# A change to a kernel

A Trainium2 kernel in raw Bass. Each change is traced through the code before it is run; then its result is given, and at the end why.

## The inputs

The reference program's inputs, by name, type and shape:

~~~text
L0_attn_x: float32 [1, 2048, 512]
L0_attn_Wq: float32 [512, 512]
L0_attn_Wk: float32 [128, 512]
L0_attn_Wv: float32 [128, 512]
L0_attn_Wo: float32 [512, 512]
L0_ffn_router_w: float32 [512, 64]
L0_ffn_router_bias: float32 [64]
L0_ffn_wg: float32 [64, 512, 128]
L0_ffn_wu: float32 [64, 512, 128]
L0_ffn_wd: float32 [64, 128, 512]
L0_ffn_swg: float32 [2, 512, 512]
L0_ffn_swu: float32 [2, 512, 512]
L0_ffn_swd: float32 [2, 512, 512]
L0_c: float32 [1, 512]
L0_wmod: float32 [512, 3072]
~~~

## The kernel

This version passes the check below. Parts that the changes do not touch are left out, as marked.

~~~python
from contextlib import ExitStack
import concourse.bass as bass
from concourse import mybir
F32 = mybir.dt.float32
BF16 = mybir.dt.bfloat16
I32 = mybir.dt.int32
U32 = mybir.dt.uint32
ALU = mybir.AluOpType
ACT = mybir.ActivationFunctionType
AX = mybir.AxisListType
P = 128
T, C = 2048, 512
NT = T // P
KC = C // P
HS, NH, NKV = 32, 16, 4
HPG = NH // NKV
SINK = 4
WT = 3
E, F, TOPK = 64, 128, 4
SH, HC = 2, 4
MAXT = 128
SLOTS = MAXT * P
# ... lines 23 to 28 stand in the diff
class Chain:
    def __init__(self, eng, sem, base=0):
        self.eng, self.sem, self.base, self.n = eng, sem, base, 0
    def step(self, ins):
        ins.then_inc(self.sem, 1)
        self.n += 1
    def last(self):
        self.eng.wait_ge(self.sem, self.base + self.n)
def wait(eng, sem, value):
    if not (isinstance(value, int) and value <= 0):
        eng.wait_ge(sem, value)
def hold(eng, g):
    eng.sem_inc(g["s_held"][eng.engine.name], 1)
def rsqrt(dve, ch, out, var, tmp):
# ... lines 43 to 48 left out
    for _ in range(3):
# ... lines 50 to 59 left out
def build_kernel(nc, x, Wq, Wk, Wv, Wo, router_w, router_bias, wg, wu, wd, swg, swu, swd, cvec, wmod, out):
    stack = ExitStack()
    with stack:
        def sb(name, shape, dt=F32, ctx=stack):
            return ctx.enter_context(nc.sbuf_tensor(name, shape, dt))
        def ps(name, shape, dt=F32, ctx=stack):
            return ctx.enter_context(nc.psum_tensor(name, shape, dt))
        def sem(name):
            return stack.enter_context(nc.semaphore(name))
        x_t = x.rearrange("b (t p) c -> p (b t) c", p=P)
# ... lines 70 to 72 left out
        slot_x = nc.dram_tensor("slot_x", [SLOTS + AHEAD_SLOTS, C], F32, kind="Internal").ap()
        slot_y = nc.dram_tensor("slot_y", [SLOTS, C], F32, kind="Internal").ap()
        X = sb("X", [P, NT, C])
        ident = sb("ident", [P, P])
        ones = sb("ones", [P, P])
        ga_row = sb("ga_row", [P, C])
        gb_row = sb("gb_row", [P, C])
        cb1_row = sb("cb1_row", [P, C])
        sb_row = sb("sb_row", [P, C])
        LG = sb("LG", [P, NT, E])
        EIDX = sb("EIDX", [P, NT, 8])
        GATE = sb("GATE", [P, NT, TOPK])
        POSI = sb("POSI", [P, NT, TOPK], I32)
        tile_expert = nc.dram_tensor("tile_expert", [1, P], I32, kind="Internal").ap()
        eid_row = sb("eid_row", [1, P], I32)
        end_row = sb("end_row", [1, E], I32)
        pairs = sb("pairs", [1, 1], I32)
        s_tile_expert = sem("s_tile_expert")
        s_held = {"DVE": sem("s_held_dve"), "Pool": sem("s_held_pool")}
# ... lines 92 to 97 stand in the diff
            A = lambda name, shape, dt=F32: sb(name, shape, dt, attn)
            WoT = A("WoT", [P, KC, C])
            V = A("V", [P, NT, P])
            Q4 = A("Q4", [P, NH, T], BF16)
# ... lines 102 to 107 stand in the diff
                attention(nc, mid, sb, ps, sem, locals())
        with ExitStack() as tail:
            dispatch(nc, tail, sb, ps, sem, locals())
        with ExitStack() as tail:
            shared_experts(nc, tail, sb, ps, sem, locals())
        with ExitStack() as tail:
            routed_experts(nc, tail, sb, ps, sem, locals())
        with ExitStack() as tail:
# ... lines 116 to 371 stand in the diff
    yT = B("yT", [P, NKV, P])
    t1 = B("t1", [P, C])
    xh = B("xh2", [P, C])
    h2 = B("h2", [P, C])
    h2t = B("h2t", [P, KC, P])
    stats = B("stats2", [P, 6])
    mv = B("mv2", [P, 2])
    rstd = B("rstd2", [P, 1])
    rt = B("rt2", [P, 2])
    v8 = B("v8", [P, 8])
    i8 = B("i8", [P, 8], U32)
    lgb = B("lgb", [P, E])
    psS = [ps(f"psS{i}", [P, C], F32, ctx) for i in range(2)]
    psT = [ps(f"psTa{i}", [P, C], F32, ctx) for i in range(2)]
    psO = ps("psO", [P, C], F32, ctx)
    psA = ps("psA", [P, C], F32, ctx)
    psX = ps("psX", [P, C], F32, ctx)
    psL = ps("psL", [P, E], F32, ctx)
    (s_mask, s_vs, s_vcur, s_scores, s_masked, s_exp, s_turned, s_copied_a, s_copied_d, s_sinkw, s_sinkt, s_sinkc,
     s_rb, s_pv, s_yu, s_y, s_part, s_proj, s_res, s_x1, s_st, s_xh, s_scaled, s_h2, s_h2w, s_h2t, s_h2c, s_h2tw,
# ... lines 392 to 400 left out
    def ahead(qt, n, by):
        qt, n = qt + (n + by) // NH, (n + by) % NH
        return None if isinstance(qt, int) and qt >= NT else (qt, n)
    def sweep(eng, slot):
        for qt in range(WT):
            for n in range(NH):
                slot(qt, n)
        with eng.Fori(WT, NT - 1) as qt:
            for n in range(NH):
                slot(qt, n)
        for qt in range(NT - 1, NT + 2):
            for n in range(NH):
# ... lines 413 to 426 stand in the diff
                sp.dma_start(g["h2t_cols"][bass.ds(i, 1)].rearrange("a p k n -> p (a k) n"), h2t[:]).then_inc(s_h2tw, 16)
            sp.wait_ge(s_h2w, 16 * NT)
# ... lines 429 to 434 stand in the diff
            def keep(m, lo, n, base, step, mult):
                pool.affine_select(out=mask[:, m, lo:lo + n], in_=mask[:, m, lo:lo + n], compare_op=ALU.is_ge,
                                   fill=-NEG, base=base, pattern=[[step, n]], channel_multiplier=mult).then_inc(s_mask, 1)
            keep(0, 0, P, 0, -1, 1)
# ... lines 439 to 445 left out
            def slot(qt, n):
                j, u = n % HPG, n // HPG
                if n == 2 and tile_in(qt, 0):
# ... lines 449 to 451 left out
                    pool.tensor_copy(Vc[:, 0:w], V[:, bass.ds(qt - (w - 1), w)]).then_inc(s_vcur, 1)
                if j == 3 and tile_in(qt, 0) and shape_of(qt)[3]:
                    G, i = qt * U + u, (qt - SINK_FROM) * U + u
                    wait(pool, s_exp, (G + 1) * HPG)
# ... lines 456 to 458 left out
                    pool.tensor_copy(skP[:, u % 2].rearrange("p (j s) -> p j s", j=HPG),
                                     S[:, b:b + HPG, KW:SW]).then_inc(s_sinkw, 1)
                if n == 8 and tile_in(qt, 1):
                    Xr = X[:, bass.ds(qt - 1, 1)].rearrange("p a c -> p (a c)")
                    wait(pool, s_res, qt)
                    pool.tensor_tensor(Xr, Xr, t1[:], ALU.add).then_inc(s_x1, 1)
                if n == 15 and tile_in(qt, 1):
                    wait(pool, s_xh, qt)
                    pool.tensor_tensor(xh[:], xh[:], g["cb1_row"][:], ALU.mult).then_inc(s_scaled, 1)
# ... lines 468 to 470 left out
                    pool.tensor_tensor(h2[:], xh[:], g["sb_row"][:], ALU.add).then_inc(s_h2, 1)
            sweep(pool, slot)
        @block.tensor
        def _(pe):
# ... lines 475 to 483 left out
            def turn(qt, n):
                wait(pe, s_exp, qt * NH + n + 1)
                wait(pe, (s_copied_a, s_copied_d)[n % 2], qt * (NH // 2) + n // 2)
                for k in range(shape_of(qt)[0] // P):
                    ins = pe.transpose(psT[n % 2][:, k * P:(k + 1) * P], S[:, n % 8, k * P:(k + 1) * P], ident[:])
                ins.then_inc(s_turned, 1)
            def sinks_turn(qt, u):
                if shape_of(qt)[3]:
                    wait(pe, s_sinkw, (qt - SINK_FROM) * U + u + 1)
                    wait(pe, s_y, qt * U + u)
                    pe.transpose(psO[0:HPG * SINK, 2 * P:3 * P], skP[:, u % 2], ident[:]).then_inc(s_sinkt, 1)
            def products(qt, u):
# ... lines 496 to 506 left out
                if sinks:
                    if isinstance(qt, int) and qt == SINK_FROM and u == 0:
                        wait(pe, s_vs, 1 + 16 * HPG)
                    pe.matmul(psO[:, 0:P], Vs[:, u, :], skT[:], start=True, stop=False, skip_group_check=True)
                for k in range(W // P):
                    for j in range(HPG):
                        ins = pe.matmul(psO[j * HS:(j + 1) * HS, 0:P], Vc[:, k, u * HS:(u + 1) * HS],
                                        PT[:, u % 2, j, k * P:(k + 1) * P], start=(k == 0 and not sinks),
                                        stop=(k == W // P - 1), skip_group_check=True)
                ins.then_inc(s_pv, 1)
            def project(qt, u):
                wait(pe, s_y, qt * U + u + 1)
                if u == 0:
                    wait(pe, s_res, qt)
                ins = pe.matmul(psA[:], yT[:, u, :], WoT[:, u, :], start=(u == 0), stop=(u == U - 1))
                ins.then_inc(s_part, 1)
            def slot(qt, n):
# ... lines 524 to 529 stand in the diff
                if j == 0 and tile_in(qt, back):
                    sinks_turn(qt - back, v)
                if j == 1 and tile_in(qt, back):
# ... lines 533 to 536 left out
                if n == 2 and tile_in(qt, 2):
                    wait(pe, s_h2, qt - 1)
                    wait(pe, s_h2c, qt - 2)
                    for k in range(KC):
                        ins = pe.transpose(psX[:, k * P:(k + 1) * P], h2[:, k::KC], ident[:])
                    ins.then_inc(s_h2t, 1)
                if n == 7 and tile_in(qt, 2):
                    wait(pe, s_h2c, qt - 1)
                    wait(pe, s_lgread, qt - 2)
# ... lines 546 to 551 stand in the diff
        @block.scalar
        def _(act):
            def exps(qt, n):
                W, k0, m, sinks = shape_of(qt)
                wait(act, s_masked, qt * NH + n + 1)
                wait(act, s_rb, qt * U + n // HPG - 1)
                w = SW if sinks else W
                act.activation(S[:, n % 8, 0:w], S[:, n % 8, 0:w], ACT.Exp, bias=nm[:, n % 8:n % 8 + 1], scale=-1.0,
                               accum_out=den[:, n % 8:n % 8 + 1]).then_inc(s_exp, 1)
            def copy(qt, n):
                W = shape_of(qt)[0]
                wait(act, s_turned, qt * NH + n + 1)
                wait(act, s_pv, qt * U + n // HPG - 1)
                act.activation(PT[:, (n // HPG) % 2, n % HPG, 0:W], psT[0][:, 0:W], ACT.Copy).then_inc(s_copied_a, 1)
            def slot(qt, n):
# ... lines 567 to 572 left out
                if j == 2 and tile_in(qt, back):
# ... lines 574 to 576 left out
                    act.activation(yU[:, v % 2, :], psO[:, 0:P], ACT.Copy).then_inc(s_yu, 1)
                if n == 4 and tile_in(qt, 2):
# ... lines 579 to 581 left out
                    act.activation(h2t[:].rearrange("p k n -> p (k n)"), psX[:], ACT.Copy).then_inc(s_h2c, 1)
# ... lines 583 to 586 left out
        def _(dve):
# ... lines 588 to 604 left out
            def step(ins):
                ins.then_inc(s_st, 1)
# ... lines 607 to 646 left out
                    dve.tensor_tensor(lgb[:], lg, g["rbias"][:], ALU.add).then_inc(s_top, 1)
# ... lines 648 to 689 left out
                    dve.tensor_tensor(t1[:], psA[:], g["ga_row"][:], ALU.mult).then_inc(s_res, 1)
# ... lines 691 to 699 left out
def dispatch(nc, ctx, sb, ps, sem, g):
    LG, EIDX, GATE, POSI = (g[k] for k in ("LG", "EIDX", "GATE", "POSI"))
    B = lambda name, shape, dt=F32: sb(name, shape, dt, ctx)
# ... lines 703 to 706 left out
    before = B("before", [P, P])
# ... lines 708 to 715 left out
    base = B("base", [P, E])
# ... lines 717 to 725 left out
    psC = ps("psC", [P, E], F32, ctx)
    s_iota, s_bef, s_cnt, s_rank, s_d, s_lk, s_ek, s_eid, s_slots = (
        sem("d_" + n) for n in ("iota", "bef", "cnt", "rank", "d", "lk", "ek", "eid", "slots"))
    s_row = [sem(f"d_row{i}") for i in range(2)]
    s_sent = [sem(f"d_sent{i}") for i in range(2)]
    with nc.Block() as block:
        @block.gpsimd
        def _(pool):
            pool.iota(iota_i[:], pattern=[[1, E]], base=0, channel_multiplier=0).then_inc(s_iota, 1)
            pool.iota(iota_pi[:], pattern=[[0, 1]], base=0, channel_multiplier=1).then_inc(s_iota, 1)
            pool.memset(before[:], 1.0).then_inc(s_bef, 1)
# ... lines 737 to 742 stand in the diff
                pool.wait_ge(s_row[b], 16 * (t // 2 + 1))
                for k in range(TOPK):
                    pool.indirect_dma_start(out=g["slot_x"], out_offset=bass.IndirectOffsetOnAxis(ap=POSI[:, t, k:k + 1], axis=0),
# ... lines 746 to 748 left out
        @block.sync
        def _(sp):
            for t in range(NT):
                b = t % 2
                if t >= 2:
                    sp.wait_ge(s_sent[b], 16 * TOPK * (t // 2))
                sp.dma_start(HR[:, b, :], g["h2_rows"][t]).then_inc(s_row[b], 16)
        @block.scalar
        def _(act):
            act.wait_ge(s_lk, 1)
            act.activation(lk[:], lk[:], ACT.Exp).then_inc(s_ek, 1)
            act.wait_ge(s_eid, 1)
            act.dma_start(g["tile_expert"].rearrange("a p -> p a"), eid_i[:]).then_inc(g["s_tile_expert"], 16)
            act.wait_ge(g["s_tile_expert"], 16)
            act.dma_start(g["eid_row"][:], g["tile_expert"]).then_inc(g["s_tile_expert"], 16)
            act.wait_ge(g["s_tile_expert"], 32)
        @block.tensor
        def _(pe):
            pe.wait_ge(s_cnt, 1)
            pe.wait_ge(s_bef, 2)
            pe.matmul(psC[:], g["ones"][:], MP[:, NT, :], start=True, stop=True).then_inc(s_rank, 1)
            for h in range(2):
                t = slice(h * NT // 2, (h + 1) * NT // 2)
                pe.matmul(psR[h][:], before[:], M[:, t, :], start=True, stop=False)
                pe.matmul(psR[h][:], g["ones"][:], MP[:, t, :], start=False, stop=True).then_inc(s_rank, 1)
        @block.vector
        def _(dve):
# ... lines 776 to 841 left out
def shared_experts(nc, ctx, sb, ps, sem, g):
    X = g["X"]
    B = lambda name, shape, dt=F32: sb(name, shape, dt, ctx)
    GT = 4
# ... lines 846 to 860 left out
    with nc.Block() as block:
        @block.sync
        def _(sp):
            sp.dma_start(WG[:], g["swg"].rearrange("s (p k) h -> p s k h", k=KC)).then_inc(s_w[0], 16)
            sp.dma_start(WU[:], g["swu"].rearrange("s (p k) h -> p s k h", k=KC)).then_inc(s_w[1], 16)
            sp.dma_start(WD[:], g["swd"].rearrange("s (c p) n -> p s c n", p=P)).then_inc(s_w[2], 16)
            for n in range(NG):
                if n >= 2:
                    sp.wait_ge(s_up, NCH * (n - 1))
                for t in range(GT):
                    sp.dma_start(HT[:, n % 2, t], g["h2t_cols"][n * GT + t]).then_inc(s_ht[n % 2], 16)
        @block.tensor
        def _(pe):
# ... lines 874 to 900 left out
        def _(act):
            for i in range(NG * NCH):
                act.wait_ge(s_gate, i + 1)
                if i >= 2:
                    act.wait_ge(s_hid, i - 1)
                act.activation(sg[:, i % 2], psG[i % 2][:], ACT.Silu).then_inc(s_silu, 1)
        @block.vector
        def _(dve):
# ... lines 909 to 921 left out
                    dve.tensor_tensor(tmp[:, i % 2], psY[i % 2][:], g["gb_row"][:], ALU.mult).then_inc(s_add, 1)
        @block.gpsimd
        def _(pool):
            for i in range(NT):
                pool.wait_ge(s_add, i + 1)
                pool.tensor_tensor(X[:, i], X[:, i], tmp[:, i % 2], ALU.add).then_inc(s_t, 1)
def routed_experts(nc, ctx, sb, ps, sem, g):
    B = lambda name, shape, dt=F32: sb(name, shape, dt, ctx)
    RING = 8
    ident = g["ident"]
# ... lines 932 to 937 left out
    hT = B("rhT", [P, 2, P])
# ... lines 939 to 948 left out
    s_wready, s_tr, s_xt, s_gu, s_silu, s_h, s_ht, s_hc, s_down, s_y = (
# ... lines 950 to 953 left out
    def sweep(eng, step, drain):
# ... lines 955 to 968 left out
    with nc.Block() as block:
        @block.gpsimd
        def _(pool):
# ... lines 972 to 1000 left out
        def _(sp):
# ... lines 1002 to 1007 left out
            def step(h, b):
                t = h * 2 + b
                load(t + 2, b)
                if not (isinstance(h, int) and h == 0):
                    store(t - 2, b)
# ... lines 1013 to 1027 left out
        def _(pe):
            def expert(t):
                return pe.value_load(g["eid_row"][0:1, bass.ds(t, 1)], min_val=0, max_val=E - 1)
            def rows(h, t, b):
                pe.wait_ge(s_x[b], 16 * (h + 1))
                wait(pe, s_xt, t - 1)
                for k in range(KC):
                    ins = pe.transpose(psX[b][:, k * P:(k + 1) * P], XT[:, b, k::KC], ident[:])
                ins.then_inc(s_tr, 1)
# ... lines 1037 to 1054 left out
            def step(h, b):
                t = h * 2 + b
                e1 = None if isinstance(h, int) and t == 0 else expert(t - 1)
                e2 = None if isinstance(h, int) and h == 0 else expert(t - 2)
                rows(h, t, b)
                if e2 is not None:
                    hidden(t - 2, b)
                if e1 is not None:
                    gate_up(t - 1, 1 - b, e1)
                if e2 is not None:
                    down(t - 2, b, e2)
# ... lines 1066 to 1075 left out
        def _(act):
            def rows(t, b):
                act.wait_ge(s_tr, t + 1)
                wait(act, s_gu, t - 1)
                act.activation(xT[:, b].rearrange("p k n -> p (k n)"), psX[b][:], ACT.Copy).then_inc(s_xt, 1)
# ... lines 1081 to 1084 left out
            def step(h, b):
                t = h * 2 + b
                rows(t, b)
                if not (isinstance(h, int) and t == 0):
                    silu(t - 1, 1 - b)
# ... lines 1090 to 1093 left out
        def _(dve):
            def mult(t, b):
# ... lines 1096 to 1105 left out
                dve.tensor_tensor(Y[:, b], psY[b][:], g["gb_row"][:], ALU.mult).then_inc(s_y, 1)
            def step(h, b):
                t = h * 2 + b
                if not (isinstance(h, int) and h == 0):
                    hidden(t - 2, b)
                if not (isinstance(h, int) and t == 0):
                    mult(t - 1, 1 - b)
                if not (isinstance(h, int) and h == 0):
                    output(h, t - 2, b)
# ... lines 1115 to 1122 left out
def combine(nc, ctx, sb, ps, sem, g):
    X, GATE, POSI = (g[k] for k in ("X", "GATE", "POSI"))
    B = lambda name, shape, dt=F32: sb(name, shape, dt, ctx)
# ... lines 1126 to 1128 left out
    s_c, s_sum, s_out = (sem("c_" + n) for n in ("c", "sum", "out"))
    with nc.Block() as block:
        @block.gpsimd
        def _(pool):
            for t in range(NT):
                b = t % NB
                wait(pool, s_sum, t - NB + 1)
                for k in range(TOPK):
                    pool.indirect_dma_start(out=YR[:, b, k, :], out_offset=None, in_=g["slot_y"],
                                            in_offset=bass.IndirectOffsetOnAxis(ap=POSI[:, t, k:k + 1], axis=0)).then_inc(s_rows[b], 16)
        @block.vector
        def _(dve):
# ... lines 1141 to 1153 left out
        def _(sp):
            for t in range(NT):
                sp.wait_ge(s_sum, t + 1)
                sp.dma_start(g["out_t"][:, t], X[:, t]).then_inc(s_out, 16)
            sp.wait_ge(s_out, 16 * NT)
# ... lines 1159 to 1172 left out
    for i, (shape, dtype) in enumerate(_OUTS):
# ... lines 1174 to 1179 left out
~~~

## The check

Each version is built for the chip and then run in the instruction-level simulator with its race detector on. The run must end, and the outputs must be finite and agree with the reference within bounds. A version can fail by a data race, a semaphore race, a deadlock, NaN or inf, wrong values, a read of memory that it has not written, or a refusal by the build. The simulator fills memory that was never written with NaN and refuses most reads of bytes that still belong to an earlier tile. The race detector takes semaphore waits and drains, with what follows from them, as order. Queue order serves between TensorE's matmuls and transposes, except in the row-tile case below; on another engine it does not order a compute instruction's write after an earlier compute instruction's read, whatever the distance. It also counts as data races, when nothing orders them, two engines on one PSUM bank and 32-partition quadrant, reads included; two matmuls from different row tiles of one tiling mode into one bank and quadrant; and two Pool instructions in which different Q7 cores both read or both write the same 16 partitions, the cores being counted from each operand's start partition. A wait on an engine's compute instruction covers its earlier compute instructions. Most reads of SBUF or PSUM bytes last written under another tensor's name are refused, padding included.

## Change 1, to the kernel above

~~~diff
--- before.py
+++ after.py
@@ -23,6 +23,8 @@
 AHEAD_SLOTS = 2 * P
 EPS = 1e-5
 NEG = -1e30
+GROUPS = 4
+GT = T // GROUPS
 SCALE = HS ** -0.5
 KW = WT * P
 SW = KW + SINK
@@ -92,6 +94,7 @@
         s_ident = sem("s_ident")
         s_in = [sem(f"s_in{i}") for i in range(10)]
         s_zero = sem("s_zero")
+        s_stacked = [sem(f"s_stacked{i}") for i in range(GROUPS)]
         s_slots_zeroed = sem("s_slots_zeroed")
         attn = ExitStack()
         with attn:
@@ -102,6 +105,8 @@
             K4 = A("K4", [P, NKV, T], BF16)
             rw = A("rw", [P, KC, E])
             rbias = A("rbias", [P, E])
+            QT = A("QT", [P, GROUPS, 2, NKV, GT], BF16)
+            KT = A("KT", [P, GROUPS, 2, GT], BF16)
             with ExitStack() as pro:
                 prologue(nc, pro, sb, ps, sem, locals())
             with ExitStack() as mid:
@@ -116,256 +121,271 @@
             combine(nc, tail, sb, ps, sem, locals())
 def prologue(nc, ctx, sb, ps, sem, g):
     X, V, Q4, K4, WoT = (g[k] for k in ("X", "V", "Q4", "K4", "WoT"))
+    QT, KT = g["QT"], g["KT"]
     ident, ones = g["ident"], g["ones"]
     s_in = g["s_in"]
     B = lambda name, shape, dt=F32: sb(name, shape, dt, ctx)
-    QT = B("QT", [P, 2, NKV, T], BF16)
-    KT = B("KT", [P, 2, T], BF16)
-    room = Q4[:].rearrange("p h t -> p (h t)").bitcast(F32)
-    WqT = room[:, 11264:13312].rearrange("p (k o) -> p k o", k=KC)
-    WkvT = room[:, 13312:14336].rearrange("p (s k o) -> p s k o", s=2, k=KC)
+    WqT = B("WqT", [P, KC, C])
+    WkvT = B("WkvT", [P, 2, KC, P])
+    xh = B("xh", [P, 2, C])
+    hT = B("hT", [P, 2, KC, P])
     cT = B("cT", [P, KC])
     sc = B("sc", [P, KC])
-    scb = room[:, 14336:14848].rearrange("p (k m) -> p k m", k=KC)
     sa_col = B("sa_col", [P, KC])
     ca1_col = B("ca1_col", [P, KC])
-    gtmp = room[:, 14848:15872].rearrange("p (s c) -> p s c", s=2)
     stats = B("stats", [P, NT, 6])
     mv = B("mv", [P, NT, 2])
     rstd = B("rstd", [P, NT])
     rt = B("rt", [P, 2, NT])
-    xh = room[:, 0:1024].rearrange("p (s c) -> p s c", s=2)
-    hT = room[:, 1024:2048].rearrange("p (s k n) -> p s k n", s=2, k=KC)
-    s_c, s_sc, s_scb, s_mod, s_modc, s_wt, s_wtc, s_dve = (
-        sem(n) for n in ("s_c", "s_sc", "s_scb", "s_mod", "s_modc", "s_wt", "s_wtc", "s_pdve"))
+    room = Q4[:].rearrange("p h t -> p (h t)").bitcast(F32)
+    wm = room[:, 0:6 * KC * C].rearrange("p (r k s n) -> p r k s n", r=3, k=KC, s=2)
+    Wqo = room[:, 6 * KC * C:8 * KC * C].rearrange("p (s o c) -> p s o c", s=2, o=KC)
+    room = K4[:].rearrange("p h t -> p (h t)").bitcast(F32)
+    Wkv = room[:, 0:2 * C].rearrange("p (s c) -> p s c", s=2)
+    scb = room[:, 2 * C:3 * C].rearrange("p (k m) -> p k m", k=KC)
+    gtmp = room[:, 3 * C:5 * C].rearrange("p (s c) -> p s c", s=2)
+    s_c, s_sc, s_scb, s_mod, s_modc, s_wt, s_wtc, s_dve, s_xh, s_tr, s_hT, s_q, s_k, s_v, s_hi, s_lo, s_vc, s_ln = (
+        sem("p_" + n) for n in ("c", "sc", "scb", "mod", "modc", "wt", "wtc", "dve", "xh", "tr", "hT", "q", "k", "v",
+                                "hi", "lo", "vc", "ln"))
+    s_wm = [sem(f"p_wm{i}") for i in range(3)]
+    psT = [ps(f"psT{i}", [P, KC, P], F32, ctx) for i in range(2)]
+    psQ = [ps(f"psQ{i}", [P, KC, P], F32, ctx) for i in range(2)]
+    psK = [ps(f"psK{i}", [P, C], F32, ctx) for i in range(2)]
+    psV = [ps(f"psV{i}", [P, C], F32, ctx) for i in range(2)]
+    psW = psT + psQ
     wmod_v = g["wmod"].rearrange("(p k) n -> p k n", k=KC)
-    SECT = 6
-    with ExitStack() as w:
-        wm = room[:, 0:4096].rearrange("p (k s n) -> p k s n", k=KC, s=2)
-        Wqo = room[:, 4096:8192].rearrange("p (s o c) -> p s o c", s=2, o=KC)
-        Wkv = room[:, 8192:9216].rearrange("p (s c) -> p s c", s=2)
-        zeros = room[:, 9216:11264]
-        psW = [ps(f"psW{i}", [P, C], F32, w) for i in range(8)]
-        s_wm = [sem(f"s_wm{i}") for i in range(3)]
-        with nc.Block() as block:
-            @block.sync
-            def _(sp):
-                sp.dma_start(cT[:], g["cvec"].rearrange("b (p k) -> (b p) k", k=KC)).then_inc(s_c, 16)
-                sp.dma_start(wm, wmod_v[:, :, 0:2 * C].rearrange("p k (s n) -> p k s n", s=2)).then_inc(s_wm[0], 16)
-                sp.dma_start(Wqo[:, 0], g["Wq"].rearrange("(o p) c -> p o c", p=P)).then_inc(s_in[0], 16)
-                sp.dma_start(Wkv[:, 0], g["Wk"]).then_inc(s_in[1], 16)
-                sp.dma_start(Wkv[:, 1], g["Wv"]).then_inc(s_in[2], 16)
-                for i in range(4):
-                    sp.dma_start(X[:, 4 * i:4 * i + 4], g["x_t"][:, 4 * i:4 * i + 4]).then_inc(s_in[3 + i], 16)
-                sp.dma_start(Wqo[:, 1], g["Wo"].rearrange("(o p) c -> p o c", p=P)).then_inc(s_in[7], 16)
-                sp.dma_start(g["rw"][:], g["router_w"].rearrange("(p k) e -> p k e", k=KC)).then_inc(s_in[8], 16)
-                sp.dma_start(g["rbias"][:], g["router_bias"].rearrange("(a e) -> a e", a=1).broadcast_to([P, E])).then_inc(s_in[9], 16)
-                for r in range(1, 3):
-                    sp.wait_ge(s_mod, 2 * r)
-                    sp.dma_start(wm, wmod_v[:, :, 2 * r * C:(2 * r + 2) * C].rearrange("p k (s n) -> p k s n", s=2)).then_inc(s_wm[r], 16)
-            @block.gpsimd
-            def _(pool):
-                pool.memset(ident[:], 0.0).then_inc(g["s_ident"], 1)
-                pool.memset(ones[:], 1.0).then_inc(g["s_ident"], 1)
-                pool.wait_ge(g["s_ident"], 2)
-                pool.affine_select(out=ident[:], in_=ident[:], compare_op=ALU.not_equal, fill=1.0, base=0,
-                                   pattern=[[-1, P]], channel_multiplier=1).then_inc(g["s_ident"], 1)
-                pool.memset(zeros, 0.0).then_inc(g["s_zero"], 1)
-                pool.wait_ge(g["s_zero"], 1)
-                slots = g["slot_x"].rearrange("(n p r) c -> n p (r c)", p=P, r=2)
-                for n in range((SLOTS + AHEAD_SLOTS) // (2 * P)):
-                    pool.dma_start(slots[n], zeros[:, 0:2 * C]).then_inc(g["s_slots_zeroed"], 16)
-                pool.wait_ge(g["s_slots_zeroed"], 16 * ((SLOTS + AHEAD_SLOTS) // (2 * P)))
-            @block.scalar
-            def _(act):
-                act.wait_ge(s_c, 16)
-                act.activation(sc[:], cT[:], ACT.Silu).then_inc(s_sc, 1)
-                for n in range(10):
-                    act.wait_ge(s_wt, n + 1)
-                    if n < 4:
-                        dst = WqT[:, n]
-                    elif n < 6:
-                        dst = WkvT[:, n - 4].rearrange("p k o -> p (k o)")
-                    else:
-                        dst = WoT[:, n - 6]
-                    act.activation(dst, psW[n % 4][:], ACT.Copy).then_inc(s_wtc, 1)
-            @block.vector
-            def _(dve):
-                ch = Chain(dve, s_dve)
-                dve.wait_ge(s_sc, 1)
+    TURNS, MODS = 2 * KC + 2, 6
+    XQ = NT // 4
+    def parts(dst, h, b, part):
+        tok = bass.ds(h % (XQ // 2) * (2 * P) + b * P, P)
+        if dst is KT:
+            return dst[:, bass.ds(h // (XQ // 2), 1), part, tok].rearrange("p a n -> p (a n)")
+        return dst[:, bass.ds(h // (XQ // 2), 1), part, :, tok].rearrange("p a g n -> p (a g) n")
+    def sweep(eng, tile):
+        for i in range(2):
+            tile(0, i, i)
+        with eng.Fori(1, NT // 2 - 1) as h:
+            for b in range(2):
+                tile(h, h * 2 + b, b)
+        for i in range(NT - 2, NT):
+            tile(NT // 2 - 1, i, i % 2)
+    with nc.Block() as block:
+        @block.sync
+        def _(sp):
+            def mod_sections(r):
+                sp.dma_start(wm[:, r], wmod_v[:, :, 2 * r * C:(2 * r + 2) * C].rearrange("p k (s n) -> p k s n", s=2)).then_inc(s_wm[r], 16)
+            sp.dma_start(cT[:], g["cvec"].rearrange("b (p k) -> (b p) k", k=KC)).then_inc(s_c, 16)
+            sp.dma_start(Wqo[:, 0], g["Wq"].rearrange("(o p) c -> p o c", p=P)).then_inc(s_in[0], 16)
+            sp.dma_start(Wkv[:, 0], g["Wk"]).then_inc(s_in[1], 16)
+            sp.dma_start(Wkv[:, 1], g["Wv"]).then_inc(s_in[2], 16)
+            for i in range(4):
+                sp.dma_start(X[:, XQ * i:XQ * (i + 1)], g["x_t"][:, XQ * i:XQ * (i + 1)]).then_inc(s_in[3 + i], 16)
+                if i == 0:
+                    mod_sections(0)
+            mod_sections(1)
+            mod_sections(2)
+            sp.dma_start(Wqo[:, 1], g["Wo"].rearrange("(o p) c -> p o c", p=P)).then_inc(s_in[7], 16)
+            sp.dma_start(g["rw"][:], g["router_w"].rearrange("(p k) e -> p k e", k=KC)).then_inc(s_in[8], 16)
+            sp.dma_start(g["rbias"][:], g["router_bias"].rearrange("(a e) -> a e", a=1).broadcast_to([P, E])).then_inc(s_in[9], 16)
+            sp.wait_ge(s_wtc, TURNS)
+            sp.wait_ge(s_modc, MODS)
+            for q in range(GROUPS - 1):
+                sp.wait_ge(s_lo, 2 * XQ * (q + 1))
+                stack_group(sp, g, q)
+        @block.gpsimd
+        def _(pool):
+            pool.memset(ident[:], 0.0).then_inc(g["s_ident"], 1)
+            pool.memset(ones[:], 1.0).then_inc(g["s_ident"], 1)
+            pool.wait_ge(g["s_ident"], 2)
+            pool.affine_select(out=ident[:], in_=ident[:], compare_op=ALU.not_equal, fill=1.0, base=0,
+                               pattern=[[-1, P]], channel_multiplier=1).then_inc(g["s_ident"], 1)
+        @block.scalar
+        def _(act):
+            act.wait_ge(s_c, 16)
+            act.activation(sc[:], cT[:], ACT.Silu).then_inc(s_sc, 1)
+            for n in range(TURNS):
+                act.wait_ge(s_wt, n + 1)
+                if n < KC:
+                    dst = WqT[:, n]
+                elif n < KC + 2:
+                    dst = WkvT[:, n - KC].rearrange("p k o -> p (k o)")
+                else:
+                    dst = WoT[:, n - KC - 2]
+                act.activation(dst, psW[n % 4][:].rearrange("p k n -> p (k n)"), ACT.Copy).then_inc(s_wtc, 1)
+            def modulated(i, b):
+                act.wait_ge(s_tr, i + 1)
+                wait(act, s_v, i - 1)
+                if isinstance(i, int) and i == 0:
+                    act.wait_ge(s_modc, 2)
                 for k in range(KC):
-                    dve.tensor_copy(scb[:, k, :], sc[:, k:k + 1].broadcast_to([P, P])).then_inc(s_scb, 1)
-                dve.wait_ge(s_mod, 1)
-                dve.tensor_copy(sa_col[:], psW[4][:, 0:KC]).then_inc(s_modc, 1)
-                dve.wait_ge(s_mod, 2)
-                dve.tensor_scalar(ca1_col[:], psW[5][:, 0:KC], 1.0, None, ALU.add).then_inc(s_modc, 1)
-                def floored(dst, src, sem_value):
-                    dve.wait_ge(s_mod, sem_value)
-                    ch.step(dve.tensor_scalar(gtmp[:, 0], src, -1.0, 0.25, ALU.mult, ALU.max))
-                    ch.last()
-                    ch.step(dve.scalar_tensor_tensor(out=gtmp[:, 0], in0=src, scalar=0.25, in1=gtmp[:, 0],
-                                                     op0=ALU.max, op1=ALU.max))
-                    ch.step(dve.tensor_scalar(gtmp[:, 1], src, 0.0, 2.0, ALU.is_ge, ALU.mult))
-                    ch.last()
-                    dve.scalar_tensor_tensor(out=dst, in0=gtmp[:, 1], scalar=-1.0, in1=gtmp[:, 0],
-                                             op0=ALU.add, op1=ALU.mult).then_inc(s_modc, 1)
-                floored(g["ga_row"][:], psW[6][:], 3)
-                dve.wait_ge(s_mod, 4)
-                dve.tensor_copy(g["sb_row"][:], psW[7][:]).then_inc(s_modc, 1)
-                dve.wait_ge(s_mod, 5)
-                dve.tensor_scalar(g["cb1_row"][:], psW[4][:], 1.0, None, ALU.add).then_inc(s_modc, 1)
-                dve.wait_ge(s_modc, 3)
-                floored(g["gb_row"][:], psW[5][:], 6)
-            @block.tensor
-            def _(pe):
-                def columns(s, bank):
-                    for c in range(KC):
-                        for k in range(KC):
-                            ins = pe.matmul(bank[:, c:c + 1], wm[:, k, s, c::KC], sc[:, k:k + 1],
-                                            start=(k == 0), stop=(k == KC - 1))
-                    ins.then_inc(s_mod, 1)
-                def rows(s, bank):
+                    ins = act.activation(hT[:, b, k, :], psT[b][:, k, :], ACT.Identity,
+                                         bias=sa_col[:, k:k + 1], scale=ca1_col[:, k:k + 1])
+                ins.then_inc(s_hT, 1)
+            def tile(h, i, b):
+                q_hi, k_hi = parts(QT, h, b, 0), parts(KT, h, b, 0)
+                if not isinstance(i, int) or i + 1 < NT:
+                    modulated(i + 1, 1 - b)
+                act.wait_ge(s_q, i + 1)
+                act.activation(q_hi, psQ[b][:], ACT.Copy, scale=-SCALE).then_inc(s_hi, 1)
+                act.wait_ge(s_k, i + 1)
+                act.activation(k_hi, psK[b][:, 0:P], ACT.Copy).then_inc(s_hi, 1)
+                act.wait_ge(s_v, i + 1)
+                act.activation(V[:, bass.ds(i, 1)].rearrange("p a c -> p (a c)"), psV[b][:, 0:P],
+                               ACT.Copy).then_inc(s_vc, 1)
+            modulated(0, 0)
+            sweep(act, tile)
+        @block.vector
+        def _(dve):
+            ch = Chain(dve, s_dve)
+            dve.wait_ge(s_sc, 1)
+            for k in range(KC):
+                dve.tensor_copy(scb[:, k, :], sc[:, k:k + 1].broadcast_to([P, P])).then_inc(s_scb, 1)
+            ln = Chain(dve, s_ln)
+            for i in range(NT):
+                if i % XQ == 0:
+                    dve.wait_ge(s_in[3 + i // XQ], 16)
+                ln.step(dve.bn_stats(stats[:, i], X[:, i]))
+                if i == XQ - 1:
+                    dve.wait_ge(s_mod, 1)
+                    dve.tensor_copy(sa_col[:], psK[0][:, 0:KC]).then_inc(s_modc, 1)
+                    dve.wait_ge(s_mod, 2)
+                    dve.tensor_scalar(ca1_col[:], psK[1][:, 0:KC], 1.0, None, ALU.add).then_inc(s_modc, 1)
+            ln.last()
+            for i in range(NT):
+                ln.step(dve.bn_aggr(mv[:, i], stats[:, i]))
+            ln.last()
+            rsqrt(dve, ln, rstd[:], mv[:, :, 1:2].rearrange("p t a -> p (t a)"), (rt[:, 0], rt[:, 1]))
+            def norm(i, b):
+                wait(dve, s_tr, i - 1)
+                dve.tensor_scalar(xh[:, b], X[:, bass.ds(i, 1)].rearrange("p a c -> p (a c)"),
+                                  mv[:, bass.ds(i, 1), 0:1].rearrange("p a b -> p (a b)"), rstd[:, bass.ds(i, 1)],
+                                  ALU.subtract, ALU.mult).then_inc(s_xh, 1)
+            def tile(h, i, b):
+                if not isinstance(i, int) or i + 2 < NT:
+                    norm(i + 2, b)
+                dve.wait_ge(s_hi, 2 * i + 1)
+                dve.scalar_tensor_tensor(out=parts(QT, h, b, 1), in0=psQ[b][:], scalar=-SCALE, in1=parts(QT, h, b, 0),
+                                         op0=ALU.mult, op1=ALU.subtract).then_inc(s_lo, 1)
+                dve.wait_ge(s_hi, 2 * i + 2)
+                dve.scalar_tensor_tensor(out=parts(KT, h, b, 1), in0=psK[b][:, 0:P], scalar=1.0, in1=parts(KT, h, b, 0),
+                                         op0=ALU.mult, op1=ALU.subtract).then_inc(s_lo, 1)
+            def floored(dst, src, sem_value):
+                dve.wait_ge(s_mod, sem_value)
+                ch.step(dve.tensor_scalar(gtmp[:, 0], src, -1.0, 0.25, ALU.mult, ALU.max))
+                ch.last()
+                ch.step(dve.scalar_tensor_tensor(out=gtmp[:, 0], in0=src, scalar=0.25, in1=gtmp[:, 0],
+                                                 op0=ALU.max, op1=ALU.max))
+                ch.step(dve.tensor_scalar(gtmp[:, 1], src, 0.0, 2.0, ALU.is_ge, ALU.mult))
+                ch.last()
+                dve.scalar_tensor_tensor(out=dst, in0=gtmp[:, 1], scalar=-1.0, in1=gtmp[:, 0],
+                                         op0=ALU.add, op1=ALU.mult).then_inc(s_modc, 1)
+            norm(0, 0)
+            norm(1, 1)
+            floored(g["ga_row"][:], psV[0][:], 3)
+            dve.wait_ge(s_mod, 4)
+            dve.tensor_copy(g["sb_row"][:], psV[1][:]).then_inc(s_modc, 1)
+            dve.wait_ge(s_mod, 5)
+            dve.tensor_scalar(g["cb1_row"][:], psK[0][:], 1.0, None, ALU.add).then_inc(s_modc, 1)
+            dve.wait_ge(s_modc, 3)
+            floored(g["gb_row"][:], psK[1][:], 6)
+            sweep(dve, tile)
+        @block.tensor
+        def _(pe):
+            def columns(s, bank):
+                for c in range(KC):
                     for k in range(KC):
-                        ins = pe.matmul(bank[:], scb[:, k, :], wm[:, k, s, :], start=(k == 0), stop=(k == KC - 1))
-                    ins.then_inc(s_mod, 1)
-                def turn(n, blocks):
-                    if n >= 4:
-                        pe.wait_ge(s_wtc, n - 3)
-                    for j, b in enumerate(blocks):
-                        ins = pe.transpose(psW[n % 4][:, j * P:(j + 1) * P], b, ident[:])
-                    ins.then_inc(s_wt, 1)
-                pe.wait_ge(s_sc, 1)
-                pe.wait_ge(s_wm[0], 16)
-                columns(0, psW[4])
-                columns(1, psW[5])
-                pe.wait_ge(g["s_ident"], 3)
-                pe.wait_ge(s_in[0], 16)
+                        ins = pe.matmul(bank[:, c:c + 1], wm[:, 0, k, s, c::KC], sc[:, k:k + 1],
+                                        start=(k == 0), stop=(k == KC - 1))
+                ins.then_inc(s_mod, 1)
+            def rows(r, s, bank):
                 for k in range(KC):
-                    turn(k, [Wqo[:, 0, o, k::KC] for o in range(KC)])
-                pe.wait_ge(s_in[1], 16)
-                turn(4, [Wkv[:, 0, k::KC] for k in range(KC)])
-                pe.wait_ge(s_in[2], 16)
-                turn(5, [Wkv[:, 1, k::KC] for k in range(KC)])
-                pe.wait_ge(s_in[7], 16)
+                    ins = pe.matmul(bank[:], scb[:, k, :], wm[:, r, k, s, :], start=(k == 0), stop=(k == KC - 1))
+                ins.then_inc(s_mod, 1)
+            def turn(n, blocks):
+                if n >= 4:
+                    pe.wait_ge(s_wtc, n - 3)
+                for j, b in enumerate(blocks):
+                    ins = pe.transpose(psW[n % 4][:, j, :], b, ident[:])
+                ins.then_inc(s_wt, 1)
+            pe.wait_ge(g["s_ident"], 3)
+            pe.wait_ge(s_in[0], 16)
+            for k in range(KC):
+                turn(k, [Wqo[:, 0, o, k::KC] for o in range(KC)])
+            pe.wait_ge(s_in[1], 16)
+            turn(KC, [Wkv[:, 0, k::KC] for k in range(KC)])
+            pe.wait_ge(s_in[2], 16)
+            turn(KC + 1, [Wkv[:, 1, k::KC] for k in range(KC)])
+            pe.wait_ge(s_sc, 1)
+            pe.wait_ge(s_wm[0], 16)
+            columns(0, psK[0])
+            columns(1, psK[1])
+            pe.wait_ge(s_scb, KC)
+            pe.wait_ge(s_wm[1], 16)
+            rows(1, 0, psV[0])
+            rows(1, 1, psV[1])
+            pe.wait_ge(s_wm[2], 16)
+            pe.wait_ge(s_modc, 2)
+            rows(2, 0, psK[0])
+            rows(2, 1, psK[1])
+            pe.wait_ge(s_in[7], 16)
+            for k in range(KC):
+                turn(KC + 2 + k, [Wqo[:, 1, o, k * P:(k + 1) * P] for o in range(KC)])
+            def turned(i, b):
+                pe.wait_ge(s_xh, i + 1)
+                wait(pe, s_hT, i - 1)
                 for k in range(KC):
-                    turn(6 + k, [Wqo[:, 1, o, k * P:(k + 1) * P] for o in range(KC)])
-                pe.wait_ge(s_scb, KC)
-                pe.wait_ge(s_wm[1], 16)
-                rows(0, psW[6])
-                rows(1, psW[7])
-                pe.wait_ge(s_wm[2], 16)
-                pe.wait_ge(s_modc, 2)
-                rows(0, psW[4])
-                rows(1, psW[5])
-    with ExitStack() as w:
-        psT = [ps(f"psT{i}", [P, KC, P], F32, w) for i in range(2)]
-        psQ = [ps(f"psQ{i}", [P, KC, P], F32, w) for i in range(2)]
-        psK = [ps(f"psK{i}", [P, C], F32, w) for i in range(2)]
-        psV = [ps(f"psV{i}", [P, C], F32, w) for i in range(2)]
-        s_xh, s_tr, s_hT, s_q, s_k, s_v, s_hi, s_lo, s_vc, s_ln, s_rep = (
-            sem(n) for n in ("s_xh", "s_tr", "s_hT", "s_q", "s_k", "s_v", "s_hi", "s_lo", "s_vc", "s_ln", "s_rep"))
-        with nc.Block() as block:
-            @block.vector
-            def _(dve):
-                def norm(i, b):
-                    dve.tensor_scalar(xh[:, b], X[:, bass.ds(i, 1)].rearrange("p a c -> p (a c)"),
-                                      mv[:, bass.ds(i, 1), 0:1].rearrange("p a b -> p (a b)"), rstd[:, bass.ds(i, 1)],
-                                      ALU.subtract, ALU.mult).then_inc(s_xh, 1)
-                def low_parts(i, b):
-                    tok = bass.ds(i * P, P)
-                    dve.wait_ge(s_hi, 2 * i + 1)
-                    dve.scalar_tensor_tensor(out=QT[:, 1, :, tok], in0=psQ[b][:], scalar=-SCALE, in1=QT[:, 0, :, tok],
-                                             op0=ALU.mult, op1=ALU.subtract).then_inc(s_lo, 1)
-                    dve.wait_ge(s_hi, 2 * i + 2)
-                    dve.scalar_tensor_tensor(out=KT[:, 1, tok], in0=psK[b][:, 0:P], scalar=1.0, in1=KT[:, 0, tok],
-                                             op0=ALU.mult, op1=ALU.subtract).then_inc(s_lo, 1)
-                for i in range(4):
-                    dve.wait_ge(s_in[3 + i], 16)
-                ch = Chain(dve, s_ln)
-                for i in range(NT):
-                    ch.step(dve.bn_stats(stats[:, i], X[:, i]))
-                ch.last()
-                for i in range(NT):
-                    ch.step(dve.bn_aggr(mv[:, i], stats[:, i]))
-                ch.last()
-                rsqrt(dve, ch, rstd[:], mv[:, :, 1:2].rearrange("p t a -> p (t a)"), (rt[:, 0], rt[:, 1]))
-                with dve.Fori(0, NT // 2) as h:
-                    for b in range(2):
-                        i = h * 2 + b
-                        dve.wait_ge(s_tr, (i + 0))
-                        norm(i, b)
-                        low_parts(i, b)
-            @block.tensor
-            def _(pe):
-                with pe.Fori(0, NT // 2) as h:
-                    for b in range(2):
-                        i = h * 2 + b
-                        pe.wait_ge(s_xh, i + 1)
-                        for k in range(KC):
-                            ins = pe.transpose(psT[b][:, k, :], xh[:, b, k::KC], ident[:])
-                        ins.then_inc(s_tr, 1)
-                        pe.wait_ge(s_hT, i + 1)
-                        pe.wait_ge(s_lo, i * 2)
-                        for o in range(KC):
-                            for k in range(KC):
-                                ins = pe.matmul(psQ[b][:, o, :], WqT[:, k, o * P:(o + 1) * P], hT[:, b, k, :],
-                                                start=(k == 0), stop=(k == KC - 1))
-                        ins.then_inc(s_q, 1)
-                        for k in range(KC):
-                            ins = pe.matmul(psK[b][:, 0:P], WkvT[:, 0, k, :], hT[:, b, k, :],
-                                            start=(k == 0), stop=(k == KC - 1))
-                        ins.then_inc(s_k, 1)
-                        pe.wait_ge(s_vc, i + 0)
-                        for k in range(KC):
-                            ins = pe.matmul(psV[b][:, 0:P], hT[:, b, k, :], WkvT[:, 1, k, :],
-                                            start=(k == 0), stop=(k == KC - 1))
-                        ins.then_inc(s_v, 1)
-            @block.scalar
-            def _(act):
-                with act.Fori(0, NT // 2) as h:
-                    for b in range(2):
-                        i = h * 2 + b
-                        tok = bass.ds(i * P, P)
-                        act.wait_ge(s_tr, i + 1)
-                        act.wait_ge(s_v, i + 0)
-                        for k in range(KC):
-                            ins = act.activation(hT[:, b, k, :], psT[b][:, k, :], ACT.Identity,
-                                                 bias=sa_col[:, k:k + 1], scale=ca1_col[:, k:k + 1])
-                        ins.then_inc(s_hT, 1)
-                        act.wait_ge(s_q, i + 1)
-                        act.activation(QT[:, 0, :, tok], psQ[b][:], ACT.Copy, scale=-SCALE).then_inc(s_hi, 1)
-                        act.wait_ge(s_k, i + 1)
-                        act.activation(KT[:, 0, tok], psK[b][:, 0:P], ACT.Copy).then_inc(s_hi, 1)
-                        act.wait_ge(s_v, i + 1)
-                        act.activation(V[:, bass.ds(i, 1)].rearrange("p a c -> p (a c)"), psV[b][:, 0:P],
-                                       ACT.Copy).then_inc(s_vc, 1)
-            @block.sync
-            def _(sp):
-                sp.wait_ge(s_lo, 2 * NT)
-                sp.wait_ge(s_v, NT)
-                n = 0
-                for j in range(HPG):
-                    for r in range(4):
-                        sp.dma_start(Q4[r * HS:(r + 1) * HS, j::HPG, :], QT[j * HS:(j + 1) * HS, r // 2, :, :]).then_inc(s_rep, 16)
-                        sp.dma_start(K4[r * HS:(r + 1) * HS, j, :], KT[j * HS:(j + 1) * HS, r % 2, :]).then_inc(s_rep, 16)
-                        n += 32
-                sp.wait_ge(s_rep, n)
+                    ins = pe.transpose(psT[b][:, k, :], xh[:, b, k::KC], ident[:])
+                ins.then_inc(s_tr, 1)
+            def tile(h, i, b):
+                if not isinstance(i, int) or i + 1 < NT:
+                    turned(i + 1, 1 - b)
+                pe.wait_ge(s_hT, i + 1)
+                wait(pe, s_lo, (i - 1) * 2)
+                for o in range(KC):
+                    for k in range(KC):
+                        ins = pe.matmul(psQ[b][:, o, :], WqT[:, k, o * P:(o + 1) * P], hT[:, b, k, :],
+                                        start=(k == 0), stop=(k == KC - 1))
+                ins.then_inc(s_q, 1)
+                if isinstance(i, int) and i == 0:
+                    pe.wait_ge(s_modc, MODS)
+                for k in range(KC):
+                    ins = pe.matmul(psK[b][:, 0:P], WkvT[:, 0, k, :], hT[:, b, k, :],
+                                    start=(k == 0), stop=(k == KC - 1))
+                ins.then_inc(s_k, 1)
+                wait(pe, s_vc, i - 1)
+                for k in range(KC):
+                    ins = pe.matmul(psV[b][:, 0:P], hT[:, b, k, :], WkvT[:, 1, k, :],
+                                    start=(k == 0), stop=(k == KC - 1))
+                ins.then_inc(s_v, 1)
+            pe.wait_ge(s_wtc, TURNS)
+            turned(0, 0)
+            sweep(pe, tile)
+def stack_group(sp, g, q):
+    tok = slice(q * T // GROUPS, (q + 1) * T // GROUPS)
+    for j in range(HPG):
+        for r in range(4):
+            rows, dst = slice(j * HS, (j + 1) * HS), slice(r * HS, (r + 1) * HS)
+            sp.dma_start(g["Q4"][dst, j::HPG, tok], g["QT"][rows, q, r // 2]).then_inc(g["s_stacked"][q], 16)
+            sp.dma_start(g["K4"][dst, j, tok], g["KT"][rows, q, r % 2]).then_inc(g["s_stacked"][q], 16)
 def attention(nc, ctx, sb, ps, sem, g):
     X, V, Q4, K4, WoT = (g[k] for k in ("X", "V", "Q4", "K4", "WoT"))
     ident, LG = g["ident"], g["LG"]
     B = lambda name, shape, dt=F32: sb(name, shape, dt, ctx)
     S_AHEAD, M_AHEAD, E_AHEAD = 3, 2, 1
     U = NKV
+    GROUP_DMAS = 2 * 4 * HPG
     mask = B("mask", [P, 4, SW], BF16)
-    S = B("S", [P, 8, SW])
+    room = g["QT"][:].rearrange("p q r h n -> p (q r h n)").bitcast(F32)
+    S = room[:, 0:8 * SW].rearrange("p (h n) -> p h n", h=8)
     den = B("den", [P, 8])
     nm = B("nm", [P, 8])
-    PT = B("PT", [P, 2, HPG, KW])
+    PT = room[:, 8 * SW:8 * SW + 2 * HPG * KW - 0].rearrange("p (s j n) -> p s j n", s=2, j=HPG)
     skP = B("skP", [P, 2, HPG * SINK])
     skT = B("skT", [HPG * SINK, P])
     Vs = B("Vs", [HPG * SINK, NKV, P])
     Vc = B("Vc", [P, WT, P])
     RB = B("RB", [P, 2, HPG, HS])
+    zeros = B("zeros", [P, 2 * C])
     rden = B("rden", [P, 2, HPG])
     s_rden = sem("a_rden")
     yU = B("yU", [P, 2, P])
@@ -413,14 +433,23 @@
                 slot(qt, n)
     def tile_in(qt, back):
         return not isinstance(qt, int) or 0 <= qt - back < NT
+    slots = g["slot_x"].rearrange("(n p r) c -> n p (r c)", p=P, r=2)
+    PIECES = SLOTS // (2 * P * NT)
+    def zero_rows(sp, i):
+        for m in range(PIECES if not isinstance(i, int) else (slots.shape[0] - PIECES * NT)):
+            sp.dma_start(slots[bass.ds(i * PIECES + m, 1)].rearrange("a p n -> (a p) n"), zeros[:]).then_inc(g["s_slots_zeroed"], 16)
     with nc.Block() as block:
         @block.sync
         def _(sp):
+            stack_group(sp, g, GROUPS - 1)
             sp.wait_ge(s_vs, 1)
             for j in range(HPG):
                 sp.dma_start(Vs[j * SINK:(j + 1) * SINK, :, j * HS:(j + 1) * HS],
                              V[0:SINK, 0, :].rearrange("p (g d) -> p g d", g=NKV)).then_inc(s_vs, 16)
+            sp.wait_ge(g["s_zero"], 1)
+            zero_rows(sp, NT)
             with sp.Fori(0, NT) as i:
+                zero_rows(sp, i)
                 sp.wait_ge(s_h2, i + 1)
                 sp.dma_start(g["h2_rows"][bass.ds(i, 1)].rearrange("a p c -> p (a c)"), h2[:]).then_inc(s_h2w, 16)
                 sp.wait_ge(s_h2c, i + 1)
@@ -429,6 +458,7 @@
             sp.wait_ge(s_h2tw, 16 * NT)
         @block.gpsimd
         def _(pool):
+            pool.memset(zeros[:], 0.0).then_inc(g["s_zero"], 1)
             pool.memset(Vs[:], 0.0).then_inc(s_vs, 1)
             pool.memset(mask[:], 0.0).then_inc(s_mask, 1)
             pool.wait_ge(s_mask, 1)
@@ -524,6 +554,9 @@
                 j, u = n % HPG, n // HPG
                 if tile_in(qt, 0):
                     turn(qt, n)
+                if isinstance(qt, int) and qt == 1 and n == 0:
+                    for q in range(1, GROUPS):
+                        pe.wait_ge(g["s_stacked"][q], GROUP_DMAS * 16)
                 if h := ahead(qt, n, S_AHEAD):
                     scores(*h)
                 back, v = (0, u - 1) if u else (1, U - 1)
@@ -546,6 +579,8 @@
                     for k in range(KC):
                         ins = pe.matmul(psL[:], h2t[:, k, :], g["rw"][:, k, :], start=(k == 0), stop=(k == KC - 1))
                     ins.then_inc(s_logit, 1)
+            pe.wait_ge(g["s_stacked"][0], GROUP_DMAS * 16)
+            pe.wait_ge(g["s_in"][8], 16)
             for n in range(S_AHEAD):
                 scores(0, n)
             sweep(pe, slot)
@@ -737,6 +772,7 @@
             pool.wait_ge(s_bef, 1)
             pool.affine_select(out=before[:], in_=before[:], compare_op=ALU.is_ge, fill=0.0, base=-1,
                                pattern=[[1, P]], channel_multiplier=-1).then_inc(s_bef, 1)
+            pool.wait_ge(g["s_slots_zeroed"], 16 * ((SLOTS + AHEAD_SLOTS) // (2 * P)))
             pool.wait_ge(s_slots, 1)
             for t in range(NT):
                 b = t % 2
~~~

### Trace

1. Hunks in order.
 - Constants GROUPS=4, GT=512; new semaphores s_stacked[0..3].
 - QT `[P,4,2,4,512]` and KT `[P,4,2,512]` bf16 now live in `attn`.
 - The prologue becomes one block: wm and Wqo in Q4's bytes, Wkv, scb and gtmp in K4's, banks psT, psQ, psK and psV, and a two-tile sweep.
 - `stack_group` issues the Q4/K4 copies per group; groups 0..2 in the prologue, group 3 in attention.
 - Attention: S and PT become views of QT's bytes; `zeros` and `zero_rows` move here; PE waits on s_stacked and s_in[8].
 - Dispatch: Pool waits for s_slots_zeroed.

2. Prologue views. wm takes 3·4·2·512 = 12288 fp32 and Wqo 4096, together 16384 fp32 = 65536 B, exactly Q4. In K4 (4096 fp32), Wkv is 0..1024, scb 1024..1536, gtmp 1536..2560. Could a stacking DMA overwrite them early? SP first does `sp.wait_ge(s_wtc, TURNS)` (10 turns copied) and `sp.wait_ge(s_modc, MODS)`. The sixth s_modc increment comes from the gb_row result, behind s_mod 6, so all reads of wm, scb and gtmp are done. Closed.

3. Prologue banks. The turns use psT and psQ as psW[n % 4]; columns use psK; rows use psV, then psK after `pe.wait_ge(s_modc, 2)`. Before `turned(0, 0)` PE waits s_wtc 10. psK's first tile product waits s_modc 6, which also covers psV's readers. PSUM is 8 banks, the full count.

4. Sweep counts. Tile 0: PE runs turned(1,1), which needs s_xh 2; DVE issued norm(0) and norm(1) earlier. psQ at tile i waits s_lo 2(i-1). Tile 2 needs 2, so tile 0's low parts are done, and those followed ACT's reads through s_hi. Middle tile 7: modulated(8,0) waits s_v 7, so tile 6's reads of hT[0] are over; turned(8,0) waits s_hT 7, so psT[0] was read. norm(9,1) waits s_tr 8, so xh[1] of tile 7 was turned. Last: i=15 calls neither turned nor norm. Loop h runs 1..6, then i=14,15 with h=7. `parts`: h=3 gives group 1, columns 256+128b, which is token 768 for i=6. ACT reads psK before s_hi 2i+2 and DVE after it; no collision there.

5. Stacking counts. Group q waits s_lo 8(q+1): 8, 16, 24, matching four tiles at two increments each. Each group issues 4·4·2 = 32 DMAs and GROUP_DMAS is 32, so 512 is reachable. Shapes `[32,4,512]` and `[32,512]` match. Group 3 is issued in attention's SP block. After `sp.wait_ge(s_lo, 24)` the prologue's SP issues group 2 and waits for no s_stacked value, so groups 1 and 2 may be in flight at the block's end.

6. Space. Through KT the persistent tensors are: X 32768, ident and ones 1024, rows 8192, LG 4096, EIDX/GATE/POSI 1024, eid/end/pairs 772, WoT 8192, V 8192, Q4 65536, K4 16384, rw and rbias 1280, QT 32768, KT 8192; sum 188420 B. Attention adds mask 3104, zeros 4096, and skP, skT, Vs, Vc, RB, yU, yT, t1, xh, h2, h2t and lgb 16768; small ones about 204. Total 212592 B against about 212,800. It fits by about 200 B; allocator padding is not printed. The prologue's 209.7 kB also fits.

7. The overlay in fp32 units. QT is 8192 fp32; each group owns 2048: group 0 is 0..2048, group 1 is 2048..4096, group 2 is 4096..6144, group 3 is 6144..8192. S is 8·388 = 3104, so 0..3104. PT is 3104..6176. Thus S head 5 (1940..2328) crosses into group 1, heads 6 and 7 lie inside it, and PT[0,0] starts at 3104, also inside group 1. PT slot 1 starts at 4640, inside group 2. The question is which wait puts the reads by the stacking DMAs before these writes.

8. PE waits only `s_stacked[0]` to 512 before `scores(0, n)`. The waits for groups 1..3 stand under `qt == 1 and n == 0`. Hand run of qt 0: turn(0,0) gives s_turned 1; ACT's `copy` for (0,0) has s_pv threshold -1 (skipped), then writes `PT[:, 0, 0, 0:W]`, from 3104 onward. PE at slot (0,0) has passed only s_stacked[0]. The write at 3104 on every partition overlaps the source `g["QT"][rows, 1, r // 2]` of group 1's DMAs. PT[0,0] at qt 0 (W at least 128) sits at offset 1056 within the group: part 1, low half, NKV row 0. The r//2 = 1 copies read exactly that.

9. Could something else order it? s_stacked is new in this change, so unchanged omitted lines cannot wait on it. The increments of group 0 say nothing of DMAs issued later, and the DMA page says completion is not FIFO per issuing engine. Could the block's end serve? A drain waits for the engine to go idle, but a DMA runs on the SDMA engines, and the Trainium skill (DMA: Bandwidth & Descriptors) gives the completion semaphore as the ordering an author has. What the block's end does for DMAs is not printed. The first later SP increments seen are the Vs copies, needed only at SINK_FROM. On the printed lines the read and the write are unordered.

10. The same holds for S head 5: scores(0,5) follows slot (0,2), and the masked result in S at 1940..2068 reaches group 1's first bytes. PT slot 1 in qt 0 (u=1, 4640) meets group 2. Group 3's 32 shared words are only columns 352..383 of PT[1,3], used once W is 384, presumably after qt 1; that part is covered by the wait.

11. Zero rows: PIECES = 4, 16·4 + 1 = 65 DMAs, and dispatch waits 16·65. `zeros` is freed before any wait on s_slots_zeroed, but it sits near byte 191500 and dispatch's tensors start near 47900; Pool waits before its scatters. K4/Q4 tokens for qt 1..3 are all group 0; group 1 tokens are first read at qt 4, after the wait.

12. Ranking: no hang, unwritten read or illegal operand was found. The forecast is a data race between the stacking DMAs of groups 1 and 2, reading QT, and the first writes of PT and S in query tile 0. It is independent of schedule for a detector that orders by semaphores. The residual doubt is whether the block's end orders outstanding DMAs.

Verdict before the run: it fails with a data race (chance of passing: 27 in 100).

### Result

The version failed with a data race.

~~~text
RaceCondition: Single-core race (core 0)
WRITE(QT) without proper synchronization with prior op READ(QT) that updates s_stacked1 to 112, but this WRITE only waited on s_stacked1 >= 0. The prior op is SDMA packets on HWDGE queue of SP (qSPDynamicHW) engines 0,1,2,3,4,5,6,7,8,9,10,11,12,13,14,15 (#52 on engine 0).
Prior Instruction I-108 :  SP DMACopy out=[dt.bfloat16@Q4_set+3146240:[[32768, 32], [8192, 4], [1, 512]]] in=[dt.bfloat16@QT_set+6144:[[16384, 32], [512, 4], [1, 512]]] queue=qSPDynamicHW mode=Copy oob_is_err=True cce_op=AluOpType.bypass single_packet=False ant_dge_precooked=False  update:S[s_stacked1]+=16
Current Instruction I-2452 : ACT Activation wait:S[a_turned]>=1 out=[dt.float32@QT_set+3104:[[8192, 128], [1, 128]]] in=[dt.float32@psTa0_set:[[512, 128], [1, 128]], 0, 1, 0] func=ActivationFunctionType.Copy  update:S[a_copied_a]++1
~~~

## Trying a fix

Step 8 found it: I-2452 writes `PT[:, 0, 0]` at fp32 3104 while I-108 reads group 1, part 1, from bf16 6144 (fp32 3072), unwaited on `s_stacked1`. PE must await all groups before `scores(0, n)`, since PT[0,3], from 4256, already enters group 2.

~~~diff
--- before.py
+++ after.py
@@ -555,7 +555,4 @@
                 if tile_in(qt, 0):
                     turn(qt, n)
-                if isinstance(qt, int) and qt == 1 and n == 0:
-                    for q in range(1, GROUPS):
-                        pe.wait_ge(g["s_stacked"][q], GROUP_DMAS * 16)
                 if h := ahead(qt, n, S_AHEAD):
                     scores(*h)
@@ -580,5 +577,6 @@
                         ins = pe.matmul(psL[:], h2t[:, k, :], g["rw"][:, k, :], start=(k == 0), stop=(k == KC - 1))
                     ins.then_inc(s_logit, 1)
-            pe.wait_ge(g["s_stacked"][0], GROUP_DMAS * 16)
+            for q in range(GROUPS):
+                pe.wait_ge(g["s_stacked"][q], GROUP_DMAS * 16)
             pe.wait_ge(g["s_in"][8], 16)
             for n in range(S_AHEAD):
~~~

Every printed S or PT write follows PE's scores or transposes, hence now the full 512 of each group. SP issues group 3 before any wait of its own in attention, so PE's earlier waits close no cycle. No space or count changes. The risks are a left-out writer of S that does not follow PE, or a second race, perhaps around the zeroing DMAs, which the first one hid. Chance of passing: 82 in 100.

The patched version passed the check.

The run confirms the cause and shows none of the second races that the forecast feared; the patched version was not run on a chip. The patch cures the fault but adds more order than needed: group 3 shares with PT only columns 352 to 383 of PT[1,3], yet it too is awaited before the first scores. So the try's sentence that PE must await all groups before `scores(0, n)` asks too much. Heads 0 to 2 of S lie in group 0's words, so the waits for groups 1 and 2 could stand after those first scores, before the first transposes into psT, and the wait for group 3 could have stayed at `qt == 1`.

## Why change 1 failed

Deciding rule: a DMA on SP's HWDGE queue is known to have finished by its full completion count; the end of the issuing block does not show it. The Trainium skill (DMA: Bandwidth & Descriptors) gives the first part and the failing run the second. The kernel before the change waited for `s_rep` to reach n, and S and PT were separate tensors. A chip could stack overwritten queries, so the harm is real; the K4 copies read KT, which S and PT do not cover.

The trace in hindsight. The forecast was right, and step 8 decided it. One side number is false: step 11's `zeros` "sits near byte 191500". In the declaration order that step 6's sum follows, mask, den, nm, skP, skT, Vs, Vc and RB precede it, which gives 188420 + 3104 + 5312 = 196836; its conclusion is unaffected. Step 9 is also wrong that the first later SP increments are the Vs copies: `stack_group(sp, g, GROUPS - 1)` stands before them and increments `s_stacked[3]`, but PE waits for that only at `qt == 1`, so the verdict is unaffected. The result settles step 9's doubt, whether the block's end orders outstanding DMAs: it does not order these, on SP's HWDGE queue. Step 6's narrow margin was enough, since the program was built. The message does not name step 10's overlaps of S and of PT slot 1, and the S part rests on left-out lines. The patched version keeps the overlay and puts the full counts of all four groups before the first scores, which covers these overlaps as well.

To carry over. When a buffer that DMAs still read is reused for new tensors, check, group by group in words, that a wait puts each DMA's reads before the first overlapping write. The DMA's own full completion count serves; so does that of a later DMA that follows it in every ring it uses, since in one ring a later packet's write comes after an earlier packet's read. The end of the issuing block did not serve here.
